# A change to a kernel

A Trainium2 kernel in Tile for eight cores. Each change is traced through the code before it is run; then its result is given, and at the end why.

## The inputs

From the reference program:

~~~python
kernel_name = 'mk_adj_ffn_d1_adj_r2_f22177'
~~~

The reference program's inputs, by name, type and shape, before any split over the cores:

~~~text
x: bfloat16 [2048, 256]
adj: bfloat16 [2048, 2048]
L0_gnn_W_sa: bfloat16 [256, 256]
L0_gnn_a_sa: bfloat16 [1, 512]
L0_gnn_W_gcnb: bfloat16 [256, 256]
L0_gnn_b_gcnb: bfloat16 [256]
L0_gnn_Wa: bfloat16 [1, 512]
L0_gnn_ba: bfloat16 [1]
L0_gnn_Wb: bfloat16 [1, 512]
L0_gnn_bb: bfloat16 [1]
L0_ffn_ln1_g: bfloat16 [256]
L0_ffn_ln1_b: bfloat16 [256]
L0_ffn_ln2_g: bfloat16 [256]
L0_ffn_ln2_b: bfloat16 [256]
L0_ffn_wq: bfloat16 [256, 256]
L0_ffn_bq: bfloat16 [256]
L0_ffn_wk: bfloat16 [256, 256]
L0_ffn_bk: bfloat16 [256]
L0_ffn_wv: bfloat16 [256, 256]
L0_ffn_bv: bfloat16 [256]
L0_ffn_wo: bfloat16 [256, 256]
L0_ffn_bo: bfloat16 [256]
L0_ffn_router_w: bfloat16 [256, 8]
L0_ffn_router_b: bfloat16 [8]
L0_ffn_w1: bfloat16 [8, 256, 1024]
L0_ffn_b1: bfloat16 [8, 1024]
L0_ffn_w2: bfloat16 [8, 1024, 256]
L0_ffn_b2: bfloat16 [8, 256]
~~~

## The kernel

This version passes the check below. Lines that stand in the diff are not repeated here, as marked.

~~~python
import numpy as np
import concourse.bass as bass
import ml_dtypes
from concourse import mybir
F32 = mybir.dt.float32
F16 = mybir.dt.float16
BF = mybir.dt.bfloat16
U32 = mybir.dt.uint32
ALU = mybir.AluOpType
AF = mybir.ActivationFunctionType
AX = mybir.AxisListType
G8 = [list(range(8))]
EPS = 1e-5
CAP = 410.0
def input_shard_spec():
    s8 = ("core_a", "core_b", "hbm")
    return {"x": (s8, None), "adj": (s8, None)}
def kernel(tc, ins, outs):
    nc = tc.nc
    out = outs[0]
    V, S, T, P, Y = nc.vector, nc.scalar, nc.tensor, nc.gpsimd, nc.sync
    I = {k.replace("L0_gnn_", "").replace("L0_ffn_", ""): v for k, v in ins.items()}
    eye = np.eye(128, dtype=np.float32)
    lt_np = np.zeros((8, 64), np.float32)
    for c in range(8):
        for r in range(c):
            lt_np[c, r * 8:(r + 1) * 8] = 1.0
    ident16_d = nc.inline_tensor(eye.astype(np.float16), name="ident16_c")
    identb_d = nc.inline_tensor(eye.astype(ml_dtypes.bfloat16), name="identb_c")
    tri_d = nc.inline_tensor(np.triu(np.ones((128, 128))).astype(np.float16), name="tri_c")
    lt_d = nc.inline_tensor(lt_np, name="lt_c")
    i2_d = nc.inline_tensor(np.concatenate([np.eye(64), np.eye(64)], 0).astype(np.float32), name="i2_c")
    with tc.sbuf_pool(name="const", bufs=1) as cp, tc.sbuf_pool(name="work", bufs=1) as wp:
# ... lines 34 to 44 stand in the diff
        S.dma_start(out=identb[:], in_=identb_d[:, :])
        W_sa = sb([128, 2, 256], BF, "W_sa")
        Y.dma_start(out=W_sa[:], in_=I["W_sa"].rearrange("(k p) d -> p k d", p=128))
        vecA = sb([6, 256], BF, "vecA")
        for r, nm in enumerate(["a_sa", "Wa", "Wb"]):
            S.dma_start(out=vecA[2 * r:2 * r + 2, :], in_=I[nm].rearrange("o (r d) -> (o r) d", r=2))
        ident16 = sb([128, 128], F16, "ident16")
        Y.dma_start(out=ident16[:], in_=ident16_d[:, :])
        adj = sb([128, 2, 2048], BF, "adj", gp)
        for t in range(2):
            Y.dma_start(out=adj[:, t, :], in_=I["adj"][t * 128:(t + 1) * 128, :])
        bab = sb([128, 2], BF, "bab")
        Y.dma_start(out=bab[:, 0:1], in_=row("ba").broadcast_to([128, 1]))
# ... lines 58 to 65 stand in the diff
        bpr = sb([1, 2, 256], BF, "bpr")
        for m, nm in enumerate(["bq", "bk"]):
            Y.dma_start(out=bpr[:, m, :], in_=row(nm))
        wqkv = sb([128, 3, 2, 256], BF, "wqkv")
        for m, nm in enumerate(["wq", "wk", "wv"]):
            Y.dma_start(out=wqkv[:, m, :, :], in_=I[nm].rearrange("(k p) d -> p k d", p=128))
        wov = sb([128, 2, 256], BF, "wov")
        Y.dma_start(out=wov[:], in_=I["wo"].rearrange("(k p) o -> p k o", p=128))
        boB = sb([128, 256], BF, "boB")
        Y.dma_start(out=boB[:], in_=row("bo").broadcast_to([128, 256]))
        i2 = sb([128, 64], F32, "i2")
# ... lines 77 to 82 stand in the diff
        S.activation(warm[:], nhalf[:], AF.Exp)
        qk = sb([128, 2, 2048], F16, "qk")
        vaug = sb([128, 16, 64], F16, "vaug")
        def stats1(src, mv, t, name):
# ... lines 87 to 109 stand in the diff
                    T.transpose(wt[:, o, k * 128:(k + 1) * 128], W_sa[:, k, o * 128:(o + 1) * 128], identb[:])
            WsT = sb([128, 2, 256], BF, "WsT")
            S.copy(WsT[:], wt[:])
            colsA = sb([128, 2, 6], F16, "colsA")
            tv = pp.tile([128, 2, 6], BF, name="tv", tag="tp", bufs=2)
# ... lines 115 to 121 stand in the diff
                    T.matmul(vps[:, k, :], lhsT=WsT[:, o, k * 128:(k + 1) * 128], rhs=colsA[:, o, 0:2], start=(o == 0), stop=(o == 1))
# ... lines 123 to 134 stand in the diff
                for k in range(2):
                    T.transpose(tp[:, k, t, :], xn[:, t, k * 128:(k + 1) * 128], ident16[:])
            S.copy(xnT[:], tp[:].rearrange("p k t i -> p k (t i)"))
            srp = pp.tile([128, 2], F32, name="srp", tag="misc", bufs=1)
            for t in range(2):
                for k in range(2):
                    T.matmul(srp[:, t:t + 1], lhsT=xnT[:, k, t * 128:(t + 1) * 128], rhs=v2c[:, k, :], start=(k == 0), stop=(k == 1))
            slb = pp.tile([128, 256], F32, name="slb", tag="slb", bufs=1)
            for k in range(2):
# ... lines 144 to 158 stand in the diff
            for g in range(4):
                tpa = pp.tile([128, 4, 256], BF, name="tpa", tag="tp", bufs=2)
                for jj in range(4):
                    for t in range(2):
                        j = g * 4 + jj
                        T.transpose(tpa[:, jj, t * 128:(t + 1) * 128], adj[:, t, j * 128:(j + 1) * 128], identb[:])
                if g < 3:
# ... lines 166 to 171 stand in the diff
            for k in range(2):
                for n, j in enumerate(order):
                    T.matmul(tps[:, k, :], lhsT=xnall[:, j // 2, j % 2, k * 128:(k + 1) * 128], rhs=adjT[:, j, :], start=(n == 0), stop=(n == 15))
            eT = sb([128, 16, 256], BF, "eT", gp)
            UT = sb([128, 2, 256], BF, "UT")
            ups = [pp.tile([128, 256], F32, name="ups%d" % k, tag="ups%d" % k, bufs=1) for k in range(2)]
            sme = [pp.tile([128, 4], F32, name="sme%d" % t, tag="tp", bufs=2) for t in range(2)]
            for j in range(16):
                ea = gp.tile([128, 256], BF, name="ea", tag="ea", bufs=4)
                S.activation(ea[:], slb[:], AF.Exp, scale=-1.0, bias=sall[:, j // 2, j % 2, 0:1])
                V.scalar_tensor_tensor(eT[:, j, :], mBL[:, j, :], sall[:, j // 2, j % 2, 1:2], ea[:], ALU.mult, ALU.min)
                for k in range(2):
# ... lines 184 to 258 stand in the diff
                    T.transpose(tph[:, k, t, :], hn[:, t, k * 128:(k + 1) * 128], ident16[:])
            V.tensor_scalar(hT[:, 0, :], tph[:, 0, :, :].rearrange("p t i -> p (t i)"), cols[:, 0, 0:1], cols[:, 0, 1:2], ALU.mult, ALU.add)
            S.activation(hT[:, 1, :], tph[:, 1, :, :].rearrange("p t i -> p (t i)"), AF.Identity, scale=cols[:, 1, 0:1], bias=cols[:, 1, 1:2])
# ... lines 262 to 268 stand in the diff
                    for b in range(2):
                        for k in range(2):
                            T.matmul(qp[:, b, :], lhsT=wqkv[:, m, k, b:256:2], rhs=hT[:, k, :], start=(k == 0), stop=(k == 1))
                        if b:
                            S.activation(qkT[:, b, m, :], qp[:, b, :], AF.Identity, bias=bperm[:, b, m:m + 1])
                        else:
                            V.tensor_scalar(qkT[:, b, m, :], qp[:, b, :], bperm[:, b, m:m + 1], None, ALU.add)
                    ns.append(cc.remote_dma_broadcast_einops(qk[0:32, m, :].rearrange("p (r t) -> p r t", r=8), qkT[:, :, m, :], remote_sem=cc.sems[i], rearrange="R (S a) b t -> S (a b) R t"))
                for t in range(2):
                    vp = pp.tile([128, 256], F32, name="vp", tag="ups%d" % t, bufs=1)
                    for k in range(2):
# ... lines 280 to 298 stand in the diff
        gpc.__exit__(None, None, None)
        gate_t = sb([1, 8], F16, "gate_t")
        Y.dma_start(out=gate_t[:], in_=vaug[0:1, 15, 0:8])
        rw = sb([128, 2, 8], BF, "rw")
        Y.dma_start(out=rw[:], in_=I["router_w"].rearrange("(k p) e -> p k e", p=128))
        rbB = sb([128, 8], BF, "rbB")
        Y.dma_start(out=rbB[:], in_=row("router_b").broadcast_to([128, 8]))
        tri16 = sb([128, 128], F16, "tri16")
        Y.dma_start(out=tri16[:], in_=tri_d[:, :])
        pid = nc.sync.partition_id()
        ltm = sb([128, 64], F32, "ltm")
        Y.dma_start(out=ltm[:], in_=lt_d[bass.ds(pid, 1), :].broadcast_to([128, 64]))
        b1r = sb([64, 128], BF, "b1r")
        Y.dma_start(out=b1r[:], in_=I["b1"].rearrange("e (b f) -> (e b) f", f=128))
        b2r = sb([8, 256], BF, "b2r")
        Y.dma_start(out=b2r[:], in_=I["b2"][:, :])
        w1 = sb([128, 8, 2, 1024], BF, "w1")
        w2 = sb([128, 8, 8, 256], BF, "w2")
        for e in range(8):
            Y.dma_start(out=w1[:, e, :, :], in_=I["w1"][e].rearrange("(k p) f -> p k f", p=128))
            Y.dma_start(out=w2[:, e, :, :], in_=I["w2"][e].rearrange("(b p) d -> p b d", p=128))
        iota8 = sb([128, 8], F32, "iota8")
        P.iota(iota8[:], [[1, 8]], base=0, channel_multiplier=0, allow_small_or_imprecise_dtypes=True)
        iota18 = sb([128, 8], F32, "iota18")
        P.iota(iota18[:], [[1, 8]], base=1, channel_multiplier=0, allow_small_or_imprecise_dtypes=True)
# ... lines 324 to 331 stand in the diff
            ctxp = {}
            cm = sb([128, 16], F16, "cm")
            def sample(qc):
                smp = pp.tile([128, 4, 128], F32, name="smp", tag="ctxp", bufs=2)
                for q in range(4):
                    T.matmul(smp[:, q, :], lhsT=qk[:, 0, qc * 512 + q * 128:qc * 512 + (q + 1) * 128], rhs=qk[:, 1, 0:2048:16], start=True, stop=True)
                V.tensor_reduce(cm[:, qc * 4:qc * 4 + 4], smp[:], AX.X, ALU.max, negate=True)
            def shift(qc):
                crow = pp.tile([128, 512], F32, name="crow", tag="ctxp", bufs=2)
                for q in range(4):
                    T.matmul(crow[32:33, q * 128:(q + 1) * 128], lhsT=cm[:, qc * 4 + q:qc * 4 + q + 1], rhs=ident16[:], start=True, stop=True)
                (V.tensor_copy if qc else S.copy)(qk[32:33, 0, qc * 512:(qc + 1) * 512], crow[32:33, :])
            def pv(grp, pt):
                for u, (qc, kt) in enumerate(grp):
                    if kt == 0:
                        ctxp[qc] = pp.tile([128, 512], F32, name="ctxp", tag="ctxp", bufs=2)
                    hf = (kt % 2) * 64
                    T.matmul(ctxp[qc][hf:hf + 64, :], lhsT=vaug[:, kt, :], rhs=pt[:, u, :], start=(kt < 2), stop=(kt > 13))
                    if kt == 15:
                        cs = ap.tile([128, 512], F32, name="cs", tag="cs", bufs=2)
                        if qc < 3:
                            V.tensor_copy(cs[:], ctxp[qc][:])
# ... lines 354 to 364 stand in the diff
            late = []
            pend = []
            sample(0)
            shift(0)
            todo = {2: lambda: sample(1), 4: lambda: shift(1), 5: lambda: sample(2), 6: lambda: shift(2), 7: lambda: sample(3), 8: lambda: shift(3)}
            for gi, grp in enumerate(groups):
                sp = pp.tile([128, 2, 512], F32, name="sp", tag="sp", bufs=3)
                for u, (qc, kt) in enumerate(grp):
                    for hf in range(2):
                        T.matmul(sp[hf * 64:(hf + 1) * 64, u, :], lhsT=qk[:, 1, kt * 128 + hf * 64:kt * 128 + hf * 64 + 64], rhs=qk[:, 0, qc * 512:(qc + 1) * 512], start=True, stop=True)
# ... lines 375 to 396 stand in the diff
        base = sb([128, 2, 256], F32, "base")
        h2T = sb([128, 2, 256], F16, "h2T")
        oh = sb([128, 2, 8], F32, "oh")
        b1c = sb([128, 64], F32, "b1c")
        acc = sb([128, 2, 256], F32, "acc")
        fin = sb([128, 2, 256], BF, "fin")
        finall = sb([128, 8, 2, 256], BF, "finall")
        mv2 = sb([128, 2, 2], F32, "mv2")
        ve2 = sb([128, 2], F32, "ve2")
        r2 = sb([128, 2], F32, "r2")
        zn = sb([128, 2, 256], F16, "zn")
        with tc.psum_pool(name="ps4", bufs=1) as pp:
            b1p = pp.tile([128, 64], BF, name="b1p", tag="small", bufs=2)
            T.transpose(b1p[:], b1r[:], identb[0:64, 0:64])
            V.tensor_copy(b1c[:], b1p[:])
            ctT = sb([128, 2, 256], F16, "ctT")
            ctp = pp.tile([128, 2, 2, 128], F16, name="ctp", tag="small", bufs=2)
            for t in range(2):
                for k in range(2):
                    T.transpose(ctp[:, t, k, :], ctxall[:, t, k * 4:(k + 1) * 4, :].rearrange("p r d -> p (r d)"), ident16[:])
                (S.copy if t else V.tensor_copy)(ctT[:, :, t * 128:(t + 1) * 128], ctp[:, t, :, :])
            for t in range(2):
                op = pp.tile([128, 256], F32, name="op", tag="op", bufs=2)
                for k in range(2):
# ... lines 421 to 428 stand in the diff
                for t in range(2):
                    T.transpose(tpz[:, k, t, :], zn[:, t, k * 128:(k + 1) * 128], ident16[:])
                V.tensor_scalar(h2T[:, k, :], tpz[:, k, :, :].rearrange("p t i -> p (t i)"), cols[:, k, 2:3], cols[:, k, 3:4], ALU.mult, ALU.add)
            lgp = pp.tile([128, 2, 8], F32, name="lgp", tag="small", bufs=2)
            mask = sb([128, 2, 8], F16, "mask")
            m8 = sb([128, 2, 8], F32, "m8")
            i8 = sb([128, 2, 8], U32, "i8")
            i8f = sb([128, 2, 2], F32, "i8f")
            lg = sb([128, 2, 8], F32, "lg")
            m1 = sb([128, 2, 8], F32, "m1")
            cnts = sb([128, 8], F32, "cnts")
            cntall = sb([128, 8, 8], F32, "cntall")
            oh16 = sb([128, 2, 8], F16, "oh16")
            ohT = sb([8, 2, 128], F16, "ohT")
            def hblock(e, fb, gT):
                hp = pp.tile([128, 256], F32, name="hp", tag="hp", bufs=3)
                for k in range(2):
                    T.matmul(hp[:], lhsT=w1[:, e, k, fb * 128:(fb + 1) * 128], rhs=h2T[:, k, :], start=(k == 0), stop=(k == 1))
                S.activation(gT[:, fb, :], hp[:], AF.Gelu, bias=b1c[:, e * 8 + fb:e * 8 + fb + 1])
            def newg():
                return wp.tile([128, 8, 256], F16, name="gT", tag="gT", bufs=2)
            for t in range(2):
                for k in range(2):
                    T.matmul(lgp[:, t, :], lhsT=h2T[:, k, t * 128:(t + 1) * 128], rhs=rw[:, k, :], start=(k == 0), stop=(k == 1))
            for t in range(2):
                V.tensor_tensor(lg[:, t, :], lgp[:, t, :], rbB[:], ALU.add)
                V.max(m8[:, t, :], lg[:, t, :])
                V.max_index(i8[:, t, :], m8[:, t, :], lg[:, t, :])
            V.tensor_copy(i8f[:], i8[:, :, 0:2])
            for t in range(2):
                V.tensor_scalar(m1[:, t, :], iota8[:], i8f[:, t, 0:1], None, ALU.is_equal)
                V.scalar_tensor_tensor(mask[:, t, :], iota8[:], i8f[:, t, 1:2], m1[:, t, :], ALU.is_equal, ALU.add)
            cnt = pp.tile([128, 8], F32, name="cnt", tag="small", bufs=2)
            for t in range(2):
                T.matmul(cnt[:], lhsT=ones16[:, 0:128], rhs=mask[:, t, :], start=(t == 0), stop=(t == 1))
            V.tensor_copy(cnts[:], cnt[:])
            V.tensor_tensor(base[:], z[:], x2[:], ALU.add)
            with tc.collective(replica_groups=G8, shared_outs=[cntall[:]], sems=1) as cc:
                n = cc.remote_dma_broadcast_einops(cntall[:], cnts[:], remote_sem=cc.sems[0], repeat="R p e -> S p R e")
                cc.wait_inc(cc.sems[0], n, acquire=[cntall[:]])
            rk = pp.tile([128, 2, 8], F32, name="rk", tag="small", bufs=2)
            T.matmul(rk[:, 0, :], lhsT=tri16[:], rhs=mask[:, 0, :], start=True, stop=True)
            T.matmul(rk[:, 1, :], lhsT=ones16[:, 0:128], rhs=mask[:, 0, :], start=True, stop=False)
            T.matmul(rk[:, 1, :], lhsT=tri16[:], rhs=mask[:, 1, :], start=False, stop=True)
            gcur = newg()
            for fb in range(8):
                hblock(0, fb, gcur)
            offm = sb([128, 8, 8], F32, "offm")
            V.tensor_tensor(offm[:].rearrange("p r e -> p (r e)"), cntall[:].rearrange("p r e -> p (r e)"), ltm[:], ALU.mult)
            offs = sb([128, 8], F32, "offs")
            V.tensor_reduce(offs[:], offm[:].rearrange("p r e -> p e r"), AX.X, ALU.add)
            rks = sb([128, 2, 8], F32, "rks")
            amax = sb([128, 2], F32, "amax")
            for t in range(2):
                V.tensor_tensor(rks[:, t, :], rk[:, t, :], offs[:], ALU.add)
                V.scalar_tensor_tensor(rks[:, t, :], rks[:, t, :], CAP, mask[:, t, :], ALU.is_le, ALU.mult)
                V.tensor_tensor(rks[:, t, :], rks[:, t, :], iota18[:], ALU.mult)
            V.tensor_reduce(amax[:], rks[:], AX.X, ALU.max)
            for t in range(2):
                V.tensor_scalar(oh[:, t, :], iota18[:], amax[:, t:t + 1], None, ALU.is_equal)
            V.tensor_copy(oh16[:], oh[:])
            ohp = pp.tile([8, 2, 128], F16, name="ohp", tag="small", bufs=2)
            for e in range(8):
                gnext = newg() if e < 7 else None
                yp = pp.tile([128, 2, 256], F32, name="yp", tag="yp", bufs=1)
                for i in range(8):
                    if gnext is not None:
                        hblock(e + 1, i, gnext)
                    for n in (2 * i, 2 * i + 1):
                        t, fb = divmod(n, 8)
                        T.matmul(yp[:, t, :], lhsT=gcur[:, fb, t * 128:(t + 1) * 128], rhs=w2[:, e, fb, :], start=(fb == 0), stop=(fb == 7))
                        if fb == 7:
                            dst = fin if e == 7 else acc
                            V.scalar_tensor_tensor(dst[:, t, :], yp[:, t, :], oh[:, t, e:e + 1], base[:, t, :] if e == 0 else acc[:, t, :], ALU.mult, ALU.add)
                if e == 0:
                    for t in range(2):
                        T.transpose(ohp[:, t, :], oh16[:, t, :], ident16[:])
                    V.tensor_copy(ohT[:], ohp[:])
                    for t in range(2):
                        bp = pp.tile([128, 256], F32, name="bp", tag="op", bufs=2)
                        T.matmul(bp[:], lhsT=ohT[:, t, :], rhs=b2r[:], start=True, stop=True)
                        V.tensor_tensor(acc[:, t, :], bp[:], acc[:, t, :], ALU.add)
                gcur = gnext
            with tc.collective(replica_groups=G8, shared_outs=[finall[:]], sems=2) as cc:
                ns = [cc.remote_dma_broadcast_einops(finall[:, :, t, :], fin[:, t, :], remote_sem=cc.sems[t], repeat="R p f -> S p R f") for t in range(2)]
                for t in range(2):
                    cc.wait_inc(cc.sems[t], ns[t], acquire=[finall[:, :, t, :]])
            ov = out.rearrange("(r t p) d -> p r t d", p=128, t=2)
            Y.dma_start(out=ov[:, :, 0, :], in_=finall[:, :, 0, :])
            Y.dma_start(out=ov[:, :, 1, :], in_=finall[:, :, 1, :])
~~~

## The check

Each version is built for the chip and then run in the instruction-level simulator with its race detector on. The run must end, and the outputs must be finite and agree with the reference within bounds. A version can fail by a data race, a semaphore race, a deadlock, NaN or inf, wrong values, a read of memory that it has not written, or a refusal by the build. The simulator fills memory that was never written with NaN and refuses most reads of bytes that still belong to an earlier tile. Tile gives a tile its slot at its first write; tiles of one tag take their slots in the order in which the code first writes them, while other ready work may be reordered; a deadlock over slots is found when the kernel is built. The race detector takes semaphore waits and drains, with what follows from them, as order. Queue order serves between TensorE's matmuls and transposes, except in the row-tile case below; on another engine it does not order a compute instruction's write after an earlier compute instruction's read, whatever the distance. It also counts as data races, when nothing orders them, two engines on one PSUM bank and 32-partition quadrant, reads included; two matmuls from different row tiles of one tiling mode into one bank and quadrant; and two Pool instructions in which different Q7 cores both read or both write the same 16 partitions, the cores being counted from each operand's start partition. A wait on an engine's compute instruction covers its earlier compute instructions. Most reads of SBUF or PSUM bytes last written under another tensor's name are refused, padding included.

## Change 1, to the kernel above

~~~diff
--- before.py
+++ after.py
@@ -34,11 +34,14 @@
         def sb(shape, dt, name, pool=cp):
             return pool.tile(shape, dt, name=name)
         ET = mybir.EngineType
-        order_c = tc.manual_schedule(engines={ET.PE, ET.Activation, ET.DVE, ET.Pool})
+        order_c = tc.manual_schedule(engines={ET.PE, ET.Activation, ET.DVE, ET.Pool, ET.SP})
         order_c.__enter__()
         gpc = tc.sbuf_pool(name="gnn", bufs=1)
         gp = gpc.__enter__()
         row = lambda nm: I[nm].rearrange("(o d) -> o d", o=1)
+        xnall = sb([128, 8, 2, 256], F16, "xnall", gp)
+        sown = sb([128, 2, 2], F32, "sown")
+        sall = sb([128, 8, 2, 2], F32, "sall")
         xs = sb([128, 2, 256], BF, "xs")
         Y.dma_start(out=xs[:], in_=I["x"].rearrange("(t p) d -> p t d", p=128))
         identb = sb([128, 128], BF, "identb")
@@ -58,8 +61,9 @@
         Y.dma_start(out=bab[:, 1:2], in_=row("bb").broadcast_to([128, 1]))
         W_g = sb([128, 2, 256], BF, "W_g")
         Y.dma_start(out=W_g[:], in_=I["W_gcnb"].rearrange("(k p) d -> p k d", p=128))
-        bgB = sb([128, 256], BF, "bgB")
-        Y.dma_start(out=bgB[:], in_=row("b_gcnb").broadcast_to([128, 256]))
+        bgz = sb([128, 256], BF, "bgz")
+        P.memset(bgz[:], 0.0)
+        Y.dma_start(out=bgz[0:1, :], in_=row("b_gcnb"))
         vecB = sb([7, 256], BF, "vecB")
         for r, nm in enumerate(["ln1_g", "ln1_b", "ln2_g", "ln2_b", "bv"]):
             Y.dma_start(out=vecB[r:r + 1, :], in_=row(nm))
@@ -77,6 +81,8 @@
         Y.dma_start(out=i2[:], in_=i2_d[:, :])
         nhalf = sb([128, 4], F32, "nhalf")
         P.memset(nhalf[:], -0.5)
+        c1 = tc.collective(replica_groups=G8, shared_outs=[sall[:], xnall[:]], sems=3)
+        cc = c1.__enter__()
         ones16 = sb([128, 512], F16, "ones16")
         V.memset(ones16[:], 1.0)
         warm = sb([128, 4], F32, "warm")
@@ -87,23 +93,18 @@
             st = wp.tile([128, 6], F32, name=name + "_st", tag="bst", bufs=2)
             V.bn_stats(st[:], src)
             V.bn_aggr(mv[:, t, :], st[:])
-        xnall = sb([128, 8, 2, 256], F16, "xnall", gp)
-        sown = sb([128, 2, 2], F32, "sown")
-        sall = sb([128, 8, 2, 2], F32, "sall")
         with tc.psum_pool(name="ps1", bufs=1) as pp:
             def warm_pe(n):
+                dm = pp.tile([128, 512], F32, name="dm", tag="zp", bufs=1)
                 for _ in range(n):
-                    dm = pp.tile([128, 512], F32, name="dm", tag="zp", bufs=1)
                     T.matmul(dm[:], lhsT=ones16[:, 0:128], rhs=ones16[:], start=True, stop=True)
-            warm_pe(9)
+            warm_pe(7)
             V.memset(vaug[:], 1.0)
             mv0 = sb([128, 2, 2], F32, "mv0")
             for t in range(2):
                 stats1(xs[:, t, :], mv0, t, "ln0")
-            ve0 = sb([128, 2], F32, "ve0")
-            V.tensor_scalar(ve0[:], mv0[:, :, 1], EPS, None, ALU.add)
             r0 = sb([128, 2], F32, "r0")
-            P.tensor_tensor(r0[:], ve0[:], nhalf[:, 0:2], ALU.pow)
+            P.scalar_tensor_tensor(r0[:], mv0[:, :, 1], EPS, nhalf[:, 0:2], ALU.add, ALU.pow)
             wt = pp.tile([128, 2, 256], BF, name="wt", tag="tp", bufs=2)
             for o in range(2):
                 for k in range(2):
@@ -115,7 +116,6 @@
             for k in range(2):
                 T.transpose(tv[:, k, :], vecA[:, k * 128:(k + 1) * 128], identb[0:6, 0:6])
             S.copy(colsA[:], tv[:])
-            warm_pe(2)
             vps = pp.tile([128, 2, 2], F32, name="vps", tag="misc", bufs=1)
             for k in range(2):
                 for o in range(2):
@@ -123,12 +123,12 @@
             xn = sb([128, 2, 256], F16, "xn")
             for t in range(2):
                 V.tensor_scalar(xn[:, t, :], xs[:, t, :], mv0[:, t, 0:1], r0[:, t:t + 1], ALU.subtract, ALU.mult)
+            xh = sb([128, 2, 256], F32, "xh")
             v1r = sb([128, 2, 128], F16, "v1r")
             v2c = sb([128, 2, 1], F16, "v2c")
             V.tensor_copy(v2c[:], vps[:, :, 1:2])
             for k in range(2):
                 V.tensor_copy(v1r[:, k, :], vps[:, k, 0:1].broadcast_to([128, 128]))
-            warm_pe(2)
             xnT = sb([128, 2, 256], F16, "xnT")
             tp = pp.tile([128, 2, 2, 128], F16, name="tpx", tag="tp", bufs=2)
             for t in range(2):
@@ -144,15 +144,22 @@
                 T.matmul(slb[:], lhsT=v1r[:, k, :], rhs=xnT[:, k, :], start=(k == 0), stop=(k == 1))
             V.tensor_scalar(sown[:, :, 0], srp[:], -1.0, None, ALU.mult)
             S.activation(sown[:, :, 1], srp[:], AF.Exp, scale=-0.01)
+            V.tensor_scalar(xh[:], xs[:], 0.5, None, ALU.add)
             BL = sb([128, 256], BF, "BL")
             S.activation(BL[:], slb[:], AF.Exp, scale=-0.01)
-            with tc.collective(replica_groups=G8, shared_outs=[sall[:], xnall[:]], sems=3) as cc:
+            if True:
                 n0 = cc.remote_dma_broadcast_einops(xnall[:, :, 0, :], xn[:, 0, :], remote_sem=cc.sems[0], repeat="R p f -> S p R f")
                 n1 = cc.remote_dma_broadcast_einops(xnall[:, :, 1, :], xn[:, 1, :], remote_sem=cc.sems[1], repeat="R p f -> S p R f")
                 n2 = cc.remote_dma_broadcast_einops(sall[:].rearrange("p r a b -> p r (a b)"), sown[:].rearrange("p a b -> p (a b)"), remote_sem=cc.sems[2], repeat="R p f -> S p R f")
                 cc.wait_inc(cc.sems[0], n0, acquire=[xnall[:, :, 0, :]])
                 cc.wait_inc(cc.sems[1], n1, acquire=[xnall[:, :, 1, :]])
                 cc.wait_inc(cc.sems[2], n2, acquire=[sall[:]])
+            c1.__exit__(None, None, None)
+            P.memset(qk[32:64, :, :], 0.0)
+            P.memset(qk[64:128, :, :], 0.0)
+            P.memset(qk[32:33, 1, :], 1.0)
+            c2 = tc.collective(replica_groups=G8, shared_outs=[qk[0:32, :, :], vaug[:, :, 0:32]], sems=3)
+            cc = c2.__enter__()
             adjT = sb([128, 16, 256], BF, "adjT", gp)
             mBL = sb([128, 16, 256], BF, "mBL", gp)
             BLq = BL[:].rearrange("p (o i) -> p o i", o=1).broadcast_to([128, 4, 256])
@@ -166,6 +173,18 @@
                     warm_pe(1)
                 S.copy(adjT[:, g * 4:(g + 1) * 4, :], tpa[:])
                 V.scalar_tensor_tensor(mBL[:, g * 4:(g + 1) * 4, :], tpa[:], 0.0, BLq, ALU.not_equal, ALU.mult)
+            cols = sb([128, 2, 5], F32, "cols")
+            bperm = sb([128, 2, 2], F32, "bperm")
+            tvb = pp.tile([128, 2, 6], BF, name="tvb", tag="tp", bufs=2)
+            for k in range(2):
+                T.transpose(tvb[:, k, 0:5], vecB[0:5, k * 128:(k + 1) * 128], identb[0:5, 0:5])
+            V.tensor_copy(cols[:], tvb[:, :, 0:5])
+            V.tensor_scalar(cols[:, :, 0], cols[:, :, 0], float((1.0 + EPS) ** -0.5), None, ALU.mult)
+            bps = pp.tile([128, 2, 2], F32, name="bps", tag="misc", bufs=1)
+            for m in range(2):
+                for b in range(2):
+                    T.matmul(bps[:, b, m:m + 1], lhsT=bpr[:, m, b:256:2], rhs=ones16[0:1, 0:1], start=True, stop=True)
+            V.tensor_copy(bperm[:], bps[:])
             order = [2 * r + t for t in range(2) for r in range(8)]
             TT = sb([128, 2, 256], F16, "TT")
             tps = pp.tile([128, 2, 256], F32, name="tps", tag="tps", bufs=1)
@@ -184,75 +203,60 @@
                     T.matmul(ups[k][:], lhsT=xnall[:, j // 2, j % 2, k * 128:(k + 1) * 128], rhs=eT[:, j, :], start=(j == 0), stop=(j == 15))
                 for t in range(2):
                     T.matmul(sme[t][:, 0:1], lhsT=eT[:, j, t * 128:(t + 1) * 128], rhs=ones16[:, 0:1], start=(j == 0), stop=(j == 15))
+                if j == 9:
+                    S.copy(TT[:], tps[:])
                 if j == 11:
-                    S.copy(TT[:], tps[:])
-            S.copy(UT[:, 0, :], ups[0][:])
-            V.tensor_copy(UT[:, 1, :], ups[1][:])
-            sup = pp.tile([128, 2, 2], F32, name="sup", tag="misc", bufs=1)
-            for t in range(2):
-                for k in range(2):
-                    T.matmul(sup[:, t, :], lhsT=TT[:, k, t * 128:(t + 1) * 128], rhs=colsA[:, k, 2:6:2], start=(k == 0), stop=False)
-                for k in range(2):
-                    T.matmul(sup[:, t, :], lhsT=xnT[:, k, t * 128:(t + 1) * 128], rhs=colsA[:, k, 3:6:2], start=False, stop=(k == 1))
-            xabs = []
-            for t in range(2):
-                xab = pp.tile([128, 2, 256], F32, name="xab", tag="zp" if t == 0 else "tps", bufs=1)
-                xabs.append(xab)
-                for k in range(2):
-                    T.matmul(xab[:, 1, :], lhsT=TT[:, k, t * 128:(t + 1) * 128], rhs=W_g[:, k, :], start=(k == 0), stop=(k == 1))
-                for k in range(2):
-                    T.matmul(xab[:, 0, :], lhsT=UT[:, k, t * 128:(t + 1) * 128], rhs=W_sa[:, k, :], start=(k == 0), stop=(k == 1))
-            tvb = pp.tile([128, 2, 6], BF, name="tvb", tag="tp", bufs=2)
-            for k in range(2):
-                T.transpose(tvb[:, k, 0:5], vecB[0:5, k * 128:(k + 1) * 128], identb[0:5, 0:5])
-            bps = pp.tile([128, 2, 2], F32, name="bps", tag="slb", bufs=1)
-            for m in range(2):
-                for b in range(2):
-                    T.matmul(bps[:, b, m:m + 1], lhsT=bpr[:, m, b:256:2], rhs=ones16[0:1, 0:1], start=True, stop=True)
-            gate = sb([128, 2, 2], F32, "gate")
-            gl = sb([128, 2, 2], F32, "gl")
+                    sup = pp.tile([128, 2, 2], F32, name="sup", tag="misc", bufs=1)
+                    for t in range(2):
+                        for k in range(2):
+                            T.matmul(sup[:, t, :], lhsT=TT[:, k, t * 128:(t + 1) * 128], rhs=colsA[:, k, 2:6:2], start=(k == 0), stop=False)
+                        for k in range(2):
+                            T.matmul(sup[:, t, :], lhsT=xnT[:, k, t * 128:(t + 1) * 128], rhs=colsA[:, k, 3:6:2], start=False, stop=(k == 1))
+                    gps = pp.tile([128, 2, 256], F32, name="gps", tag="zp", bufs=1)
+                    for t in range(2):
+                        T.matmul(gps[:, t, :], lhsT=ones16[:, 0:128], rhs=bgz[:], start=True, stop=False)
+                        for k in range(2):
+                            T.matmul(gps[:, t, :], lhsT=TT[:, k, t * 128:(t + 1) * 128], rhs=W_g[:, k, :], start=False, stop=(k == 1))
+                    gate = sb([128, 2, 2], F32, "gate")
+                    gl = sb([128, 2, 2], F32, "gl")
+                    V.tensor_tensor(gl[:], sup[:], bab[:].rearrange("p (o c) -> p o c", o=1).broadcast_to([128, 2, 2]), ALU.add)
+                if j == 13:
+                    S.activation(gate[:], gl[:], AF.Tanh, scale=0.5)
+                    V.tensor_scalar(gate[:], gate[:], 0.5, 0.5, ALU.mult, ALU.add)
+            t0 = sb([128, 2, 256], F32, "t0")
             sums = sb([128, 2], F32, "sums")
-            V.tensor_tensor(gl[:], sup[:], bab[:].rearrange("p (o c) -> p o c", o=1).broadcast_to([128, 2, 2]), ALU.add)
-            for t in range(2):
-                V.tensor_scalar(sums[:, t:t + 1], sme[t][:, 0:1], 1e-5, None, ALU.add)
-            S.activation(gate[:], gl[:], AF.Tanh, scale=0.5)
-            V.reciprocal(sums[:], sums[:])
-            V.tensor_scalar(gate[:], gate[:], 0.5, 0.5, ALU.mult, ALU.add)
-            V.tensor_tensor(gate[:, :, 0], gate[:, :, 0], sums[:], ALU.mult)
             x2 = sb([128, 2, 256], F32, "x2")
-            xh = sb([128, 2, 256], F32, "xh")
             mv1 = sb([128, 2, 2], F32, "mv1")
-            vv = sb([128, 2, 2], F32, "vv")
             rr = sb([128, 2, 2], F32, "rr")
             hn = sb([128, 2, 256], F16, "hn")
             y = sb([128, 2, 256], F32, "y")
             hT = sb([128, 2, 256], F16, "hT")
-            cols = sb([128, 2, 5], F32, "cols")
-            bperm = sb([128, 2, 2], F32, "bperm")
             bvr = sb([128, 2, 128], BF, "bvr")
-            t0s, t1s, ths = [], [], []
-            for t in range(2):
-                t0 = wp.tile([128, 256], F32, name="t0", tag="t0", bufs=2)
+            S.activation(t0[:, 0, :], gps[:, 0, :], AF.Copy, scale=gate[:, 0, 1:2])
+            S.copy(UT[:, 0, :], ups[0][:])
+            V.tensor_copy(UT[:, 1, :], ups[1][:])
+            xab = pp.tile([128, 2, 256], F32, name="xab", tag="tps", bufs=1)
+            for t in range(2):
+                for k in range(2):
+                    T.matmul(xab[:, t, :], lhsT=UT[:, k, t * 128:(t + 1) * 128], rhs=W_sa[:, k, :], start=(k == 0), stop=(k == 1))
+            for t in range(2):
+                V.tensor_scalar(sums[:, t:t + 1], sme[t][:, 0:1], 1e-5, None, ALU.add)
+            V.reciprocal(sums[:], sums[:])
+            V.tensor_tensor(gate[:, :, 0], gate[:, :, 0], sums[:], ALU.mult)
+            S.activation(t0[:, 1, :], gps[:, 1, :], AF.Copy, scale=gate[:, 1, 1:2])
+            t1s, ths = [], []
+            for t in range(2):
                 t1 = wp.tile([128, 256], F32, name="t1", tag="t1", bufs=2)
                 th = wp.tile([128, 256], F32, name="th", tag="th", bufs=2)
-                S.activation(t1[:], xabs[t][:, 0, :], AF.Copy, scale=gate[:, t, 0:1])
-                V.tensor_tensor(t0[:], xabs[t][:, 1, :], bgB[:], ALU.add)
-                V.scalar_tensor_tensor(t1[:], t0[:], gate[:, t, 1:2], t1[:], ALU.mult, ALU.add)
+                V.scalar_tensor_tensor(t1[:], xab[:, t, :], gate[:, t, 0:1], t0[:, t, :], ALU.mult, ALU.add)
+                S.activation(th[:], t1[:], AF.Tanh, scale=0.5)
                 ths.append(th)
-                t1s.append(t1)
-            for t in range(2):
-                S.activation(ths[t][:], t1s[t][:], AF.Tanh, scale=0.5)
-            V.tensor_scalar(xh[:], xs[:], 0.5, None, ALU.add)
             for t in range(2):
                 V.scalar_tensor_tensor(x2[:, t, :], ths[t][:], 0.5, xh[:, t, :], ALU.mult, ALU.add)
                 stats1(x2[:, t, :], mv1, t, "ln1")
-                V.tensor_scalar(vv[:, t, 0:1], mv1[:, t, 1:2], 1.0 + EPS, EPS * EPS, ALU.mult, ALU.add)
-                P.tensor_tensor(rr[:, t, 0:1], vv[:, t, 0:1], nhalf[:, 0:1], ALU.pow)
-            V.tensor_copy(cols[:], tvb[:, :, 0:5])
-            V.tensor_copy(bperm[:], bps[:])
-            V.tensor_scalar(vv[:, :, 1], mv1[:, :, 1], EPS, None, ALU.add)
+                P.scalar_tensor_tensor(rr[:, t, 0:1], mv1[:, t, 1:2], EPS * EPS / (1.0 + EPS), nhalf[:, 0:1], ALU.add, ALU.pow)
+            warm_pe(3)
             tph = pp.tile([128, 2, 2, 128], F16, name="tph", tag="tp", bufs=2)
-            warm_pe(5)
             for t in range(2):
                 V.tensor_scalar(hn[:, t, :], x2[:, t, :], mv1[:, t, 0:1], rr[:, t, 0:1], ALU.subtract, ALU.mult)
                 for k in range(2):
@@ -262,7 +266,7 @@
             cbB = sb([128, 256], F32, "cbB")
             qkT = sb([128, 2, 2, 256], F16, "qkT")
             vown = sb([128, 2, 256], F16, "vown")
-            with tc.collective(replica_groups=G8, shared_outs=[qk[0:32, :, :], vaug[:, :, 0:32]], sems=3) as cc:
+            if True:
                 ns = []
                 for i, m in enumerate((1, 0)):
                     qp = pp.tile([128, 2, 256], F32, name="qp", tag="zp" if m else "tps", bufs=1)
@@ -280,19 +284,21 @@
                         T.matmul(vp[:], lhsT=hT[:, k, t * 128:(t + 1) * 128], rhs=wqkv[:, 2, k, :], start=(k == 0), stop=(k == 1))
                     (V.tensor_copy if t else S.copy)(vown[:, t, :], vp[:])
                 ns.append(cc.remote_dma_broadcast_einops(vaug[:, :, 0:32].rearrange("p (r t) d -> p r t d", r=8), vown[:], remote_sem=cc.sems[2], rearrange="R p t (S d) -> S p R t d"))
+                P.scalar_tensor_tensor(rr[:, :, 1], mv1[:, :, 1], EPS, nhalf[:, 0:2], ALU.add, ALU.pow)
                 cc.wait_inc(cc.sems[0], ns[0], acquire=[qk[0:32, 1, :]])
                 cc.wait_inc(cc.sems[1], ns[1], acquire=[qk[0:32, 0, :]])
                 cc.wait_inc(cc.sems[2], ns[2], acquire=[vaug[:, :, 0:32]])
-            V.memset(qk[32:64, :, :].bitcast(F32), 0.0)
-            V.memset(qk[64:128, :, :].bitcast(F32), 0.0)
-            V.memset(qk[32:33, 1, :], 1.0)
+            c2.__exit__(None, None, None)
+            ctxn = sb([128, 16, 32], F16, "ctxn")
+            ctxall = sb([128, 2, 8, 32], F16, "ctxall")
+            c3 = tc.collective(replica_groups=G8, shared_outs=[ctxall[:]], sems=1)
+            cc = c3.__enter__()
             for k in range(2):
                 S.activation(bvr[:, k, :], cols[:, k, 4:5].broadcast_to([128, 128]), AF.Copy)
             cbp = pp.tile([128, 256], F32, name="cbp", tag="slb", bufs=1)
             for k in range(2):
                 T.matmul(cbp[:], lhsT=bvr[:, k, :], rhs=wov[:, k, :], start=(k == 0), stop=(k == 1))
             V.tensor_tensor(cbB[:], cbp[:], boB[:], ALU.add)
-            P.tensor_tensor(rr[:, :, 1], vv[:, :, 1], nhalf[:, 0:2], ALU.pow)
             for t in range(2):
                 V.tensor_scalar(y[:, t, :], x2[:, t, :], mv1[:, t, 0:1], rr[:, t, 1:2], ALU.subtract, ALU.mult)
             warm_pe(6)
@@ -324,8 +330,6 @@
         apc = tc.sbuf_pool(name="att", bufs=1)
         ap = apc.__enter__()
         SC = 1.0 / float(np.sqrt(32.0))
-        ctxn = sb([128, 16, 32], F16, "ctxn")
-        ctxall = sb([128, 2, 8, 32], F16, "ctxall")
         with tc.psum_pool(name="ps3", bufs=1) as pp:
             units = [(qc, kt) for qc in range(4) for kt in range(16)]
             groups = [units[i:i + 2] for i in range(0, 64, 2)]
@@ -354,11 +358,13 @@
                         else:
                             V.tensor_copy(cs[:, 0:256], ctxp[qc][:, 0:256])
                             S.copy(cs[:, 256:512], ctxp[qc][:, 256:512])
-                        late.append((qc, cs))
+                        late.append(finish(qc, cs))
             def finish(qc, cs):
                 tq = pp.tile([128, 4, 64], F32, name="tq", tag="ctxp", bufs=2)
                 for q in range(4):
                     T.matmul(tq[:, q, :], lhsT=cs[:, q * 128:(q + 1) * 128], rhs=i2[:], start=True, stop=True)
+                    if qc < 3 and q < 3:
+                        yield
                 rc = wp.tile([128, 4, 1], F32, name="rc", tag="rc", bufs=2)
                 V.reciprocal(rc[:], tq[:, :, 32:33])
                 V.tensor_tensor(ctxn[:, qc * 4:qc * 4 + 4, :], tq[:, :, 0:32], rc[:].broadcast_to([128, 4, 32]), ALU.mult)
@@ -375,22 +381,22 @@
                 pt = ap.tile([128, 2, 512], BF, name="pt", tag="pt", bufs=4)
                 S.activation(pt[:], sp[:], AF.Exp, scale=SC)
                 pend.append((grp, pt))
-                was = list(late)
                 if len(pend) > 2:
                     pv(*pend.pop(0))
-                for it in was:
-                    finish(*it)
-                    late.remove(it)
+                if late and next(late[0], 1):
+                    late.pop(0)
                 if gi in todo:
                     todo[gi]()
             V.tensor_tensor(y[:], y[:], cbB[:].rearrange("p (o d) -> p o d", o=1).broadcast_to([128, 2, 256]), ALU.add)
             while pend:
                 pv(*pend.pop(0))
             for it in late:
-                finish(*it)
-        with tc.collective(replica_groups=G8, shared_outs=[ctxall[:]], sems=1) as cc:
+                for _ in it:
+                    pass
+        if True:
             n = cc.remote_dma_broadcast_einops(ctxall[:], ctxn[:], remote_sem=cc.sems[0], rearrange="R p (S t) d -> S p t R d")
             cc.wait_inc(cc.sems[0], n, acquire=[ctxall[:]])
+        c3.__exit__(None, None, None)
         order_c.__exit__(None, None, None)
         apc.__exit__(None, None, None)
         z = sb([128, 2, 256], F32, "z")
@@ -421,8 +427,7 @@
                     T.matmul(op[:], lhsT=ctT[:, k, t * 128:(t + 1) * 128], rhs=wov[:, k, :], start=(k == 0), stop=(k == 1))
                 V.tensor_tensor(z[:, t, :], op[:], y[:, t, :], ALU.add)
                 stats1(z[:, t, :], mv2, t, "ln2")
-                V.tensor_scalar(ve2[:, t:t + 1], mv2[:, t, 1:2], EPS, None, ALU.add)
-                P.tensor_tensor(r2[:, t:t + 1], ve2[:, t:t + 1], nhalf[:, 0:1], ALU.pow)
+                P.scalar_tensor_tensor(r2[:, t:t + 1], mv2[:, t, 1:2], EPS, nhalf[:, 0:1], ALU.add, ALU.pow)
                 V.tensor_scalar(zn[:, t, :], z[:, t, :], mv2[:, t, 0:1], r2[:, t:t + 1], ALU.subtract, ALU.mult)
             tpz = pp.tile([128, 2, 2, 128], F16, name="tpz", tag="small", bufs=2)
             for k in range(2):
~~~

### Trace

1. Hunks in order.
- Schedule: `ET.SP` joins the manual order; `xnall`, `sown` and `sall` are declared earlier.
- Bias: `bgB` (broadcast) becomes `bgz`, zeroed by Pool with row 0 loaded by DMA.
- Collective `c1` (3 semaphores) is entered before the statistics.
- `warm_pe` takes one `dm` tile per call; counts change. `ve0`, `vv` and the writes of `ve2` give way to `P.scalar_tensor_tensor`.
- `xh` moves up. `c1` exits, Pool fills `qk[32:128]`, and `c2` enters.
- `cols`, `bperm`, `tvb` (tag `tp`) and `bps` (now tag `misc`) move before the GCN loop.
- `TT` copies at j=9; `sup`, `gps` (tag `zp`) and `gl` at j=11; `gate` at j=13; `xab` is one tile (tag `tps`).
- rr[:, :, 1] moves into `c2`. `c3` is entered early with `ctxall`.
- `finish` becomes a generator, stepped once per group.
- LN2 uses the fused Pool form.

2. Manual order with SP: can a DMA early in the SP order wait on something that needs a later one? The bgz DMA waits for `P.memset(bgz[:], 0.0)`, which has no input. The other loads before `c1` write fresh tiles. `gate_t` reads vaug, after `wait_inc` on vaug in program order; w1 and w2 follow it. No printed SP instruction waits on a later load, so no cycle forms.

3. bgz: does a matmul give the bias? `lhsT=ones16[:, 0:128], rhs=bgz[:]` sums 128 partitions; 127 are zero from the memset and row 0 holds b_gcnb, so each output row is the bias. The memset and DMA overlap under one tile name and Tile orders them. Every byte is written.

4. Collective `c1`: `cc` stays bound to `c1` until `c2`, and all three broadcasts use semaphores 0 to 2 with matching waits. Its outputs have no earlier local writer. Peers' data reaches a declared shared output, and the acquires of both xnall halves and sall precede their printed reads.

5. Can `c2` signals reach a peer still inside `c1`? A core gets past `c1`'s waits only after every peer has sent its three broadcasts, so each peer has already passed its own readiness check for `c1`. The same holds from `c2` to `c3`. How the builder places signals and semaphore clears is not printed; the program order of the managers is the same on all cores. They do not close in nesting order with `ps1` (`c1` opens before it and closes inside; `c3` opens inside it and closes after). The earlier kernel already closes `order_c` before `apc`, opened inside it, so managers of that kind need not nest; for collectives the printed lines do not say.

6. qk fills on Pool: `qk[32:64]`, `qk[64:128]`, then `qk[32:33, 1, :]`. Counted from the start partition, core 0 serves 32-47 in both the first and the third write, so among these three fills no two cores write the same 16 partitions; the second is disjoint. The shared output is only `qk[0:32]`, so remote data does not overlap. Row 32 of plane 0 is rewritten later by `shift`, under the same name. The memset of vaug to 1.0 still comes before `c2` enters.

7. PSUM tags in `ps1`: tp 2, and one each of zp, misc, slb, tps, ups0 and ups1, make 8 banks.
- tp: wt, tv, tpx, tpa (four), tvb, sme0, sme1, tph. tvb is freed by the cols copy before the second sme needs a slot; tph waits for a sums read, which comes earlier in DVE order.
- misc: vps, srp, bps, sup. srp is read into sown before bps; bps is read into bperm before sup.
- zp: dm, gps, dm of `warm_pe(3)`, qp, then dm of `warm_pe(6)`. The dm of `warm_pe(3)` waits for both ScalarE reads of gps, which need only gps and gate column 1.
- tps: tps is read at j=9, xab is written after the loop, then qp for m=0.

8. Does the GCN loop lock up? At j=9 ScalarE waits for tps, whose matmuls all precede the loop on TensorE. At j=11 TensorE runs sup and gps after j=11's products, and DVE waits on sup for gl; TensorE then needs eT of j=12, which DVE writes after gl. TensorE needs nothing from gl, so the chain moves. At j=13 gl is long issued.

9. Accumulation bits. gps t=0 starts with the bias matmul, adds k=0,1 and finishes before t=1's start clears the bank's bits. The Trainium skill's PSUM page says such a clear leaves data, so t=0 survives. xab and sup likewise run one group after another. sme and ups have their own banks.

10. Values. Before, the gated sum was xab0·g0 + (xab1+b)·g1; now t0 = gps·g1 and t1 = xab·g0 + t0. Column 1 of gate is read while DVE scales column 0; the bytes are disjoint. For LN1, ((1+e)v+e²)^-½ equals (1+e)^-½ times (v+e²/(1+e))^-½; the factor is applied to cols[:, :, 0], which scales hn in both hT halves. rr[:, :, 1] is (v+e)^-½ as before.

11. Is `P.scalar_tensor_tensor` legal? All operands are fp32 in SBUF: mv (stride 2), nhalf and the result; no PSUM is touched. The pow operation already ran on Pool as `tensor_tensor`. The Trainium skill does not say whether Pool takes the three-operand form; this stays a small build risk.

12. DVE reads in the new t1 line: one PSUM tensor (xab), a pointer scalar and SBUF t0. Only one tensor input comes from PSUM, as the Trainium skill's PSUM page requires.

13. Generator in attention, tag `ctxp` with 2 slots: can tq, now held over four groups, starve it? pv lags two groups, so ctxp[0] starts at gi=2 and kt=15 comes at gi=9. At gi=9 tq0 takes the slot left by the last crow (shift(3), gi=8) and writes q=0; `next` gives None and stays listed. At gi=10 ctxp[1] takes ctxp[0]'s slot, freed by the cs copy, and q=1 runs. q=2 comes at gi=11, q=3 and the reads at gi=12; `next(...,1)` returns 1 and it pops. The last todo is gi=8, so no smp or crow intrudes. qc=1 repeats at gi=17 to 20 with ctxp[2] at 18, qc=2 at 25 to 28 with ctxp[3] at 26.

14. Last trip: after gi=31 two groups remain; kt=15 of qc=3 appends a generator, and the drain loop runs it with no yield. All sixteen ctxn blocks are written before the broadcast. cs has 2 slots and each is held four groups of eight. Each tq write starts and stops alone, so interleaving with pv's other bank changes nothing.

15. `c3`: ctxall is fresh, has no local write, and is read only after its `wait_inc`. `cc` is not rebound between. The early ctxn and ctxall cost 1 KiB each per partition.

16. Weighing: no fault was followed to a failure. The riskiest new access is tq, held across groups in the two-slot `ctxp` tag; it closes because `todo` ends at 8 and ctxp is copied to cs before the next ctxp. What remains is the build's view of the Pool form and the early collectives. The forecast is a pass.

Verdict before the run: it passes the check (chance of passing: 77 in 100).

### Result

The version was refused by the build.

~~~text
ValueError: I-181: Engine Pool is invalid for TensorScalarPtr instruction. Must be DVE. A scalar_tensor_tensor runs only on the Vector engine (DVE), and the compiler refuses the program. Use nc.vector.scalar_tensor_tensor
~~~

## Trying a fix

Step 11 left open whether Pool takes the three-operand form; I-181 answers no: it is a TensorScalarPtr instruction, DVE only. The message names no line; `r0`, both `rr` columns and `r2` share the form. DVE must add; Pool keeps `tensor_tensor` pow, already accepted in the original kernel.

~~~diff
--- before.py
+++ after.py
@@ -105,5 +105,6 @@
                 stats1(xs[:, t, :], mv0, t, "ln0")
             r0 = sb([128, 2], F32, "r0")
-            P.scalar_tensor_tensor(r0[:], mv0[:, :, 1], EPS, nhalf[:, 0:2], ALU.add, ALU.pow)
+            V.tensor_scalar(r0[:], mv0[:, :, 1], EPS, None, ALU.add)
+            P.tensor_tensor(r0[:], r0[:], nhalf[:, 0:2], ALU.pow)
             wt = pp.tile([128, 2, 256], BF, name="wt", tag="tp", bufs=2)
             for o in range(2):
@@ -255,5 +256,6 @@
                 V.scalar_tensor_tensor(x2[:, t, :], ths[t][:], 0.5, xh[:, t, :], ALU.mult, ALU.add)
                 stats1(x2[:, t, :], mv1, t, "ln1")
-                P.scalar_tensor_tensor(rr[:, t, 0:1], mv1[:, t, 1:2], EPS * EPS / (1.0 + EPS), nhalf[:, 0:1], ALU.add, ALU.pow)
+                V.tensor_scalar(rr[:, t, 0:1], mv1[:, t, 1:2], EPS * EPS / (1.0 + EPS), None, ALU.add)
+                P.tensor_tensor(rr[:, t, 0:1], rr[:, t, 0:1], nhalf[:, 0:1], ALU.pow)
             warm_pe(3)
             tph = pp.tile([128, 2, 2, 128], F16, name="tph", tag="tp", bufs=2)
@@ -285,5 +287,6 @@
                     (V.tensor_copy if t else S.copy)(vown[:, t, :], vp[:])
                 ns.append(cc.remote_dma_broadcast_einops(vaug[:, :, 0:32].rearrange("p (r t) d -> p r t d", r=8), vown[:], remote_sem=cc.sems[2], rearrange="R p t (S d) -> S p R t d"))
-                P.scalar_tensor_tensor(rr[:, :, 1], mv1[:, :, 1], EPS, nhalf[:, 0:2], ALU.add, ALU.pow)
+                V.tensor_scalar(rr[:, :, 1], mv1[:, :, 1], EPS, None, ALU.add)
+                P.tensor_tensor(rr[:, :, 1], rr[:, :, 1], nhalf[:, 0:2], ALU.pow)
                 cc.wait_inc(cc.sems[0], ns[0], acquire=[qk[0:32, 1, :]])
                 cc.wait_inc(cc.sems[1], ns[1], acquire=[qk[0:32, 0, :]])
@@ -428,5 +431,6 @@
                 V.tensor_tensor(z[:, t, :], op[:], y[:, t, :], ALU.add)
                 stats1(z[:, t, :], mv2, t, "ln2")
-                P.scalar_tensor_tensor(r2[:, t:t + 1], mv2[:, t, 1:2], EPS, nhalf[:, 0:1], ALU.add, ALU.pow)
+                V.tensor_scalar(ve2[:, t:t + 1], mv2[:, t, 1:2], EPS, None, ALU.add)
+                P.tensor_tensor(r2[:, t:t + 1], ve2[:, t:t + 1], nhalf[:, 0:1], ALU.pow)
                 V.tensor_scalar(zn[:, t, :], z[:, t, :], mv2[:, t, 0:1], r2[:, t:t + 1], ALU.subtract, ALU.mult)
             tpz = pp.tile([128, 2, 2, 128], F16, name="tpz", tag="small", bufs=2)
~~~

All four printed uses of the refused form are gone, and the split keeps each formula and the factor folded into `cols`. The in-place pow reads and writes the same elements, so each Q7 core stays on its own partitions, and no tile is added. Tile orders the DVE add before the Pool pow. The remaining risk is a second fault that the build refusal hid, most likely in the collectives entered early or in the manual order with SP. A pass is more likely than not. Chance of passing: 72 in 100.

The patched version passed the check.

The run confirms that the build accepts `V.tensor_scalar` with `P.tensor_tensor` at all four places; nothing was run on a chip. The patch cures the fault for the check and gives up the fused instruction, so a DVE add again precedes each Pool power. No hunk was tested alone. "DVE must add" is too strong: the Trainium skill's GPSIMD page describes a `TENSOR_TENSOR` add, which a filled epsilon tile could feed.

## Why change 1 failed

The deciding rule comes from the message: a `scalar_tensor_tensor` runs only on the Vector engine, whatever its ALU operations, dtypes and memory. Before the change, each printed power on Pool was a `tensor_tensor`, fed by a `V.tensor_scalar` that added the epsilon term, and the printed `scalar_tensor_tensor` calls, such as the one that writes `mBL`, were on `V`.

On a chip. The build refuses this version, so no program exists and nothing reaches a chip.

The trace in hindsight. Step 11 asked the right question, "Is `P.scalar_tensor_tensor` legal?", and checked dtypes and memory. It noted that pow already ran on Pool as `tensor_tensor`, which shows that the ALU operation is accepted there, not the instruction form. It then set the matter down as "a small build risk", and step 16 named tq in the `ctxp` tag as the riskiest access.

The split in the kernel before the change was a hint, a reason to weigh the risk of the fused form heavily, though it proves no rule.

Step 10's algebra for LN1 agrees with the patched version, which keeps `EPS * EPS / (1.0 + EPS)` and passed. Steps 5 and 13 looked into the early collectives and the held tq; the patched version leaves those lines as they are.

Step 5's premise, that a core gets past `c1`'s waits only after every peer has sent, is worded too widely. By default `cc.wait_inc` executes nothing and holds no engine; this core's later reads and writes of the acquired buffers wait for the count. That slip played no part in the refusal.

To carry over. When a change fuses two instructions into one on another engine, check that this engine accepts the fused instruction form; an ALU operation accepted there in `tensor_tensor` does not show that `scalar_tensor_tensor` is.
